# A change to a kernel

A Trainium2 kernel in raw Bass. Each change is traced through the code before it is run; then its result is given, and at the end why.

## The inputs

From the reference program:

~~~python
kernel_name = 'mk_conv_preact_d4_conv_nhwc768_r4_536b5c'
~~~

The reference program's inputs, by name, type and shape:

~~~text
x: float32 [1, 16, 16, 192]
L0_conv_qkv_w: float32 [192, 576]
L0_conv_qkv_b: float32 [576]
L0_conv_proj_w: float32 [192, 192]
L0_conv_proj_b: float32 [192]
L0_conv_rel_pos_h: float32 [31, 16]
L0_conv_rel_pos_w: float32 [31, 16]
L1_conv_wq: float32 [192, 192]
L1_conv_bq: float32 [192]
L1_conv_wk: float32 [192, 192]
L1_conv_bk: float32 [192]
L1_conv_wv: float32 [192, 192]
L1_conv_bv: float32 [192]
L1_conv_wo: float32 [192, 192]
L1_conv_bo: float32 [192]
L1_conv_attn_biases: float32 [12, 2]
L1_conv_ln1_g: float32 [192]
L1_conv_ln1_b: float32 [192]
L1_conv_ln3_g: float32 [192]
L1_conv_ln3_b: float32 [192]
L1_conv_w1: float32 [192, 768]
L1_conv_b1: float32 [768]
L1_conv_w2: float32 [768, 192]
L1_conv_b2: float32 [192]
L2_conv_registers: float32 [16, 192]
L2_conv_qkv_w: float32 [576, 192]
L2_conv_qkv_b: float32 [576]
L2_conv_out_w: float32 [192, 192]
L2_conv_out_b: float32 [192]
L3_conv_qkv_w: float32 [576, 192]
L3_conv_qkv_b: float32 [576]
L3_conv_proj_w: float32 [192, 192]
L3_conv_proj_b: float32 [192]
L3_conv_rel_pos_h: float32 [63, 16]
L3_conv_rel_pos_w: float32 [63, 16]
~~~

## The kernel

This version passes the check below. Parts that the changes do not touch are left out, as marked.

~~~python
from contextlib import ExitStack
import numpy as np
import concourse.bass as bass
from concourse import mybir
from concourse.alu_op_type import AluOpType as ALU
ACT = mybir.ActivationFunctionType
AX = mybir.AxisListType
F32 = mybir.dt.float32
F32R = mybir.dt.float32r
BF16 = mybir.dt.bfloat16
SIDE = 16
T = SIDE * SIDE
C = 192
CC = 96
NC = C // CC
HD = 16
NH = C // HD
HPC = CC // HD
P = 128
NG = 3
GH = 4
NPR = 6
DMA_WARM = (2, 3, 0, 2)
TURNS = ((0,), (1,), (2, 3), (4, 5), (6, 7), (8, 9, 10, 11))
COPIES = ((0,), (1,), (2, 3), (4, 5), (6, 7), (8, 9), (10, 11))
TURN_OF = {h: t for t, heads in enumerate(TURNS) for h in heads}
COPY_OF = {h: c for c, heads in enumerate(COPIES) for h in heads}
REG_SLOTS = (2, 6, 10)
AFTER_MAXIMA = (8, 9)
COPIED_AFTER = {1: 2, 2: 3, 4: 4, 6: 5, 7: 6}
NREG = 16
FF = 768
FM = FF // P
KEY0 = NREG
REG1 = KEY0 + T
KW = REG1 + 32
REACH = (SIDE // 2 + 3) * SIDE
WINDOW = NREG + REACH
GN_GROUP = C // 32
GN_EPS = 1e-5
LN_EPS = 1e-5
NREL = 2 * SIDE - 1
QK_SCALE = HD ** -0.5
MASKED = -2.0 ** 100
LAYERS = 4
REL_LAYERS = (0, 3)
TURNED = HD // 2 * HPC
KEYS_AT = 64
PACKED = KEYS_AT + TURNED
Q2 = NG * P
BLOCKS = 7
FREE = P - BLOCKS * HD
Q_HIGH, Q_LOW, Q_AGAIN, ROW_HIGH, COL_HIGH, ROW_LOW, COL_LOW = range(BLOCKS)
VEC = {name: 2 * n for n, name in enumerate(
    [f"bk{l}" for l in range(LAYERS)] + ["bkp"]
    + [f"{v}{l}" for l in range(LAYERS) for v in ("bq", "bo")] + ["bqp", "ln1g", "ln1b", "ln3g", "ln3b", "b2"])}
HOT_HALF = NH // 2
SCALED = ("w0", "w2", "w1", "wp", "w3")
def build(nc, a, out):
    with ExitStack() as ctx:
        def sb(name, shape, dt=F32):
            return ctx.enter_context(nc.sbuf_tensor(name, shape, dt))
        def key_column(l):
            return Q2 if l in REL_LAYERS else C
        def rows_of(stack, block, first=0, last=T):
            return stack[FREE + block:P:BLOCKS, :, first:last]
        def ps(name, shape):
            return ctx.enter_context(nc.psum_tensor(name, shape, F32))
        X = sb("X", [CC, NC, T])
        XN = sb("XN", [CC, NC, T])
        FL = sb("FL", [CC, NC, T])
        DV = sb("DV", [CC, NC, T])
        SQ = sb("SQ", [CC, NC, T])
        EPS = sb("EPS", [P, 1])
        ONES = sb("ONES", [1, P])
        VE = sb("VE", [P, 2])
        Y0 = sb("Y0", [P, 2])
        YN = sb("YN", [P, 2])
        QF = sb("QF", [CC, NC, T])
        KF = sb("KF", [CC, NC, T])
        QH = sb("QH", [CC, NC, T], F32R)
        QL = sb("QL", [CC, NC, T], F32R)
        KH = sb("KH", [CC, NC, T], F32R)
        KL = sb("KL", [CC, NC, T], F32R)
        QHL = sb("QHL", [P, NG, T], F32R)
        RF = {part: sb(f"RF{part}", [TURNED, NC, T]) for part in "qk"}
        RH = sb("RH", [P, NG, T], F32R)
        RL = sb("RL", [P, NG, T], F32R)
        QS = [sb(f"QS{i}", [P, NH, T], F32R) for i in range(2)]
        KS = sb("KS", [P, NH, KW], F32R)
        VX = sb("VX", [P, 2, NH, 32])
        VR = sb("VR", [P, NH, 32])
        PR = sb("PR", [P, NPR, 2 * T])
        PG = [sb(f"PG{i}", [P, T]) for i in range(2)]
        NM = sb("NM", [P, len(TURNS), 2, P], F32R)
        TURNED_U = sb("TURNED_U", [P, T // 32, 32])
        TURNED_O = sb("TURNED_O", [P, T // 32, 32])
        RD = sb("RD", [P, T // 32, 1])
        O = [sb(f"O{i}", [P, T]) for i in range(NG)]
        SUMS = sb("SUMS", [CC, NC, 2])
        SQUARED = sb("SQUARED", [CC, NC, T])
        GM = sb("GM", [CC, NC, 2])
        GT = sb("GT", [CC, 6, NC])
        WQKV = [sb(f"WQKV{l}", [CC, NC, key_column(l) + 2 * C]) for l in range(LAYERS)]
        WP = sb("WP", [CC, NC, NC * PACKED])
        WO = [sb(f"WO{l}", [P, NG, C]) for l in range(LAYERS)]
        VB = sb("VB", [1, LAYERS, C])
# ... lines 108 to 110 left out
        VECS = sb("VECS", [PACKED, 2 * len(VEC)])
        QBIAS = sb("QBIAS", [P, len(REL_LAYERS), NG])
        RELT = sb("RELT", [P, 4, GH * 32])
        RELH = sb("RELH", [P, 4, GH * 32], F32R)
        RELL = sb("RELL", [P, 4, GH * 32], F32R)
        ROPE = sb("ROPE", [PACKED, 2, T])
        GAVG = sb("GAVG", [CC, CC])
        ONESC = sb("ONESC", [CC, CC])
        HOT = sb("HOT", [P, T])
        PCOL = sb("PCOL", [P, 3])
        ABT = sb("ABT", [P, 2, NH])
        ABH = sb("ABH", [P, 2, NH], F32R)
        ABL = sb("ABL", [P, 2, NH])
        ABS = sb("ABS", [P, 3, NH])
        REGT = sb("REGT", [CC, NC, P])
        KRF = sb("KRF", [CC, NC, NREG])
        KRH = sb("KRH", [CC, NC, NREG], F32R)
        KRL = sb("KRL", [CC, NC, NREG], F32R)
        VRB = sb("VRB", [P, C])
        WARM = sb("WARM", [P, 512], BF16)
        IDF = sb("IDF", [P, P])
        IDR = sb("IDR", [P, P], F32R)
        RINGS = [[ps(f"RING{r}{i}", [P, 512]) for i in range(2)] for r in range(2)]
        PA = ps("PA", [P, 512])
        PB = ps("PB", [P, 512])
        PC = [ps(f"PC{i}", [P, 512]) for i in range(2)]
        def hidden(m):
            return PR[:, m // 2, m % 2 * T:(m % 2 + 1) * T]
        RING_OF = {"q": 1, "w": 1, "vr": 1, "r": 1, "e": 1, "f": 1}
        MAXIMA = [PB, RINGS[0][1], RINGS[0][0]]
        def ring_order(l):
            found = [("q", l, 0), ("w", l, 0)] if l in REL_LAYERS else []
            found += [("vr", 1, 0)] if l == 1 else []
            for h in range(NH):
                if l == 2 and h in REG_SLOTS:
                    found.append(("r", l, h // GH))
                if h not in AFTER_MAXIMA:
                    found.append(("e", l, h))
            if l == 1:
                found += [("f", l, m) for m in range(FM // 2)]
            return found
        def readers(kind, l, i):
            return {"e": [("probs", i + 1)], "r": [("reg probs", i + 1)],
                    "f": [("hid", 2 * i + 2)], "q": [("ql", NG)], "w": [("rel l", 4)], "vr": [("vr", 1)]}[kind]
        uses = [[], []]
        for l in range(LAYERS):
            for use in ring_order(l):
                uses[RING_OF[use[0]]].append(use)
        number = {use: n for ring in uses for n, use in enumerate(ring)}
        def rel_bank(l, w, b):
            if w == 0:
                return PC[b]
            return slot("w", l, 0) if b else PA
        def rel_psum(l, w, b):
            terms = rel_bank(l, w, b)[0:64, 0:NG * P]
            if w == 0:
                return terms.rearrange("p (r g c) -> p g r c", r=SIDE // 2, g=NG)
            return terms.rearrange("p (c g r) -> p g r c", c=SIDE // 2, g=NG)
        def q_psum(l, g):
            return PA[:, g * T:(g + 1) * T] if g < 2 else slot("q", l, 0)[:, 0:T]
        def chunk_psum(part, l, i):
            bank = PA if part == "q" else PB
            if l not in REL_LAYERS:
                return (PC[part == "k"] if i else bank)[0:CC, 0:T]
            return bank[0:CC, i * T:(i + 1) * T]
        def swapped_rows(part):
            return slice(KEYS_AT, PACKED) if part == "k" else slice(0, TURNED)
        def swapped_psum(i):
            return (PC[0] if i else PA)[0:PACKED, T:2 * T]
        def rel_part(tile, w, b):
            if w == 0:
                return tile[0:64, :, :].rearrange("p g (b r c) -> p b g r c", b=2, r=SIDE // 2)[:, b]
            return tile[64:128, :, :].rearrange("p g (r b c) -> p b g r c", r=SIDE, b=2)[:, b]
        def reach(l, k):
            if l != 2:
                return slice(0, T)
            return slice(T - REACH, T) if k else slice(0, REACH)
        def half(tile, l, k):
            n = REACH if l == 2 else T
            return tile[:, k * n:(k + 1) * n]
        def turn_bank(t):
            return PC[1] if t in (1, 3) else PA
        def exponents(l, h):
            return RINGS[0][h % 2] if h in AFTER_MAXIMA else slot("e", l, h)
        def slot(*use):
            return RINGS[RING_OF[use[0]]][number[use] % 2]
# ... lines 197 to 211 left out
        signals |= {"q psum": {0: NG, 1: NC, 2: NC, 3: NG}, "k psum": {0: 1, 1: NC, 2: NC, 3: 1},
                    "turned": {1: 4 * NC}, "qf": {1: NC}, "kf": {1: NC},
                    "qh": {0: NG, 1: NC, 2: NC, 3: NG}, "ql": {0: NG, 1: NC, 2: NC, 3: NG},
                    "q stack": {l: (7 if l in REL_LAYERS else 3) * 16 for l in range(LAYERS)}, "later heads": {l: 4 * 16 for l in (1, 2)}, "later keys": {l: 2 * 16 for l in (1, 2)}}
        signals |= {"x": {l: 3 * NC if l == 1 else NC for l in range(LAYERS)}, "sums": {0: 1}}
        signals |= {name: {l: count for l in REL_LAYERS} for name, count in {
            "rel psum": 4, "rel h": 4, "rel l": 4, "second heads": 4 * 16, "third heads": 4 * 16,
            "second queries": 3 * 16, "third queries": 3 * 16}.items()}
        signals |= {name: {t: count for t in (1, 3)} for name, count in {
            "ln mean": 1, "dev": 2, "sq": 2, "ln var psum": 1, "ln ve": 1, "ln ln": 1, "ln y0": 1, "ln yn": 1, "ln spread": 1, "ln t": 2, "ni": 2}.items()}
        signals |= {name: {2: NG} for name in ("reg psum", "reg probs")}
        signals |= {name: {1: 0} for name in ("kr f", "vr", "hid")}
        names += [name for name in signals if name not in names]
        sems = {name: ctx.enter_context(nc.semaphore(name.replace(" ", "_"))) for name in names}
        def sem(name):
            return sems[name]
        def upto(name, l, count):
            return sems[name], sum(c for k, c in signals[name].items() if k < l) + count
        def loaded(eng, *what):
            for name in what:
                eng.wait_ge(sem(f"{name} loaded"), 16)
        def vec(name, i, rows=slice(0, CC)):
            return VECS[rows, VEC[name] + i:VEC[name] + i + 1]
        block = ctx.enter_context(nc.Block())
        @block.sync
        def _(sync):
            def load(wanted):
                for name, tile, src in wanted:
                    dst = tile[:, :, :] if len(tile.shape) == 3 else tile[:, :]
                    sync.dma_start(dst, a[src]).then_inc(sem(f"{name} loaded"), 16)
            load(loads)
            for l in range(LAYERS):
                def move(signal, stack, src, done, count=None):
                    sync.wait_ge(*upto(signal, l, count or signals[signal][l]))
                    sync.dma_start(stack.bitcast(F32), src.bitcast(F32)).then_inc(sem(done), 16)
                queries = QS[l % 2]
                if l == 1:
                    sync.wait_ge(sem("ab rows"), NH)
                if l not in REL_LAYERS:
# ... lines 251 to 256 left out
                    continue
                def move_group(signal, block, src, g, count):
                    move(signal, rows_of(queries, block)[:, g * GH:(g + 1) * GH], src[:, g, :],
                         ("q stack", "second heads", "third heads")[g], count)
                def high_queries(g):
                    for block in (Q_AGAIN, Q_HIGH):
                        move_group("qh", block, QHL[0:64], g, g + 1)
                def low_queries(g):
                    move_group("ql", Q_LOW, QHL[64:128], g, g + 1)
# ... lines 266 to 269 left out
                for block in (Q_HIGH, Q_LOW):
                    move("kh", rows_of(KS, block, KEY0, REG1), KH[:, :, :], "k stack")
                move("kl", rows_of(KS, Q_AGAIN, KEY0, REG1), KL[:, :, :], "k stack")
                for g in range(NG):
                    for w in range(2):
                        for name, block, src in (("rel h", ROW_HIGH, RH), ("rel l", ROW_LOW, RL)):
                            move_group(name, block + w, src[64 * w:64 * w + 64], g, 2 * w + 2)
                if l == 0:
                    sync.wait_ge(*upto("third heads", 0, 4 * 16))
                    load(later_loads)
            sync.wait_ge(*upto("x", 3, 1))
            sync.dma_start(out[:, 0, :], X[:, 0, :]).then_inc(sem("stored"), 16)
            sync.wait_ge(sem("stored"), 32)
# ... lines 283 to 302 left out
            def scale_keys(name, w, first=C):
                loaded(pool, name)
                g.tensor_scalar(w[:, :, first:first + C], w[:, :, first:first + C], QK_SCALE, None, ALU.mult)\
                    .then_inc(sem("k scaled"), 1)
                pool.wait_ge(sem("k scaled"), 2 + SCALED.index(name))
# ... lines 308 to 315 left out
            def move_later_keys(l):
                pool.wait_ge(*upto("kh", l, NC))
                for block in (Q_HIGH, Q_LOW):
                    pool.dma_start(rows_of(KS, block, KEY0, REG1)[:, HPC:NH].bitcast(F32), KH[:, 1, :].bitcast(F32))\
                        .then_inc(sem("later keys"), 16)
# ... lines 321 to 368 left out
                    g.tensor_tensor(QL[:, 1, :], QF[:, 1, :], QH[:, 1, :].bitcast(F32), ALU.subtract).then_inc(sem("ql"), 1)
                    move_later_keys(1)
        @block.scalar
        def _(act):
            n = [0]
            def link(ins):
                n[0] += 1
                ins.then_inc(sem("act chain"), 1)
                act.wait_ge(sem("act chain"), n[0])
            A = nc.scalar.activation
            def rel_parts():
                loaded(act, "relt")
                A(RELH[:, :, :], RELT[:, :, :], ACT.Copy).then_inc(sem("rel hi"), 1)
            def hot_rows():
                loaded(act, "hot")
                A(KS[:, 0:HOT_HALF, KEY0:REG1], HOT[:, None, :].to_broadcast([P, HOT_HALF, T]), ACT.Copy)\
                    .then_inc(sem("hot rows"), 1)
            def register_keys():
                act.wait_ge(sem("kr psum"), 1)
                for i in range(NC):
                    A(KRF[:, i, :], RINGS[0][1][0:CC, i * NREG:(i + 1) * NREG], ACT.Identity,
                      bias=vec("bk2", i)).then_inc(sem("kr f"), 1)
            def squares(l):
                if l == 0:
                    loaded(act, "x")
                for i in range(NC):
                    if l:
                        act.wait_ge(*upto("x", l - 1, signals["x"][l - 1] - NC + i + 1))
                    A(SQUARED[:, i, :], X[:, i, :], ACT.Square, accum_out=SUMS[:, i, 1:2]).then_inc(sem("squares"), 1)
            def rsqrt_gn(l):
                act.wait_ge(*upto("ve", l, NC))
                if l == 0:
                    act.wait_ge(sem("eps"), 1)
                link(A(GT[:, 1, :], GT[:, 0, :], ACT.Ln, scale=-1.0, bias=EPS[0:CC, :]))
                A(GT[:, 2, :], GT[:, 1, :], ACT.Exp, scale=-0.5).then_inc(sem("y0"), 1)
            def layer_norm(t):
                for i in range(NC):
                    act.wait_ge(*upto("dev", t, i + 1))
                    A(SQ[:, i, :], DV[:, i, :], ACT.Square).then_inc(sem("sq"), 1)
                act.wait_ge(*upto("ln var psum", t, 1))
                A(Y0[:, :], PB[:, 0:2], ACT.Ln, bias=EPS[:, :]).then_inc(sem("ln ln"), 1)
                act.wait_ge(*upto("ln ln", t, 1))
                A(Y0[:, :], Y0[:, :], ACT.Exp, scale=-0.5).then_inc(sem("ln y0"), 1)
                g, b = ("ln1g", "ln1b") if t == 1 else ("ln3g", "ln3b")
                for i in range(NC):
                    act.wait_ge(*upto("ln t", t, i + 1))
                    A(XN[:, i, :], SQ[:, i, :], ACT.Identity, bias=vec(b, i), scale=vec(g, i))\
                        .then_inc(sem("ni"), 1)
            def k_high(l, i):
                act.wait_ge(*upto("k psum", l, i + 1 if l == 2 else 1))
                A(KH[:, i, :], chunk_psum("k", l, i), ACT.Identity, bias=vec(f"bk{l}", i)).then_inc(sem("kh"), 1)
            def move_keys(l):
                act.wait_ge(*upto("kh", l, 1))
                for block in (Q_HIGH, Q_LOW):
                    act.dma_start(rows_of(KS, block, KEY0, REG1)[:, 0:HPC].bitcast(F32), KH[:, 0, :].bitcast(F32))\
                        .then_inc(sem("k stack"), 16)
            def queries_keys(l):
                if l == 1:
                    for i in range(NC):
                        act.wait_ge(*upto("qf", 1, i + 1))
                        A(QH[:, i, :], QF[:, i, :], ACT.Copy).then_inc(sem("qh"), 1)
                        act.wait_ge(*upto("kf", 1, i + 1))
                        A(KH[:, i, :], KF[:, i, :], ACT.Copy).then_inc(sem("kh"), 1)
                        if i == 0:
                            move_keys(l)
                if l == 2:
                    for i in range(NC):
                        act.wait_ge(*upto("q psum", l, i + 1))
                        A(QH[:, i, :], chunk_psum("q", l, i), ACT.Identity, bias=vec("bq2", i))\
                            .then_inc(sem("qh"), 1)
                        k_high(l, i)
                        if i == 0:
                            move_keys(l)
                if l in REL_LAYERS:
                    if l == 0:
                        loaded(act, "qbias")
                    for g in range(NG):
                        act.wait_ge(*upto("q psum", l, max(g + 1, 2)))
                        A(QHL[:, g, :], q_psum(l, g), ACT.Identity, bias=QBIAS[:, REL_LAYERS.index(l), g:g + 1])\
                            .then_inc(sem("qh"), 1)
                if l in REL_LAYERS:
                    for i in range(NC):
                        k_high(l, i)
                    for w in range(2):
                        for b in range(2):
                            act.wait_ge(*upto("rel psum", l, 2 * w + b + 1))
                            A(rel_part(RH, w, b), rel_psum(l, w, b), ACT.Copy).then_inc(sem("rel h"), 1)
            def value_columns(l):
                act.wait_ge(*upto("v psum", l, 1))
                if l == 0:
                    act.wait_ge(sem("backgrounds"), 2)
                for c in range(2):
                    A(VX[:, c, :, 0:HD], RINGS[0][0][:, c * C:(c + 1) * C].rearrange("p (h d) -> p h d", h=NH),
                      ACT.Copy).then_inc(sem("v"), 1)
            def maxima(l, c):
                heads = COPIES[c]
                t = TURN_OF[heads[0]]
                act.wait_ge(*upto("mt psum", l, t + 1))
                A(QS[l % 2][0:GH, heads[0]:heads[-1] + 1, :], turn_bank(t)[0:GH, None, 0:T].to_broadcast([GH, len(heads), T]),
                  ACT.Copy).then_inc(sem("mt"), 1)
            def probs(l, h):
                act.wait_ge(*upto("scores", l, h + 1))
                if h >= NPR:
                    act.wait_ge(*upto("pv", l, h - NPR + 1))
                n = 2 * (REACH if l == 2 else T)
                A(PR[:, h % NPR, 0:n], exponents(l, h)[:, 0:n], ACT.Exp).then_inc(sem("probs"), 1)
            def reg_probs(l, g):
                act.wait_ge(*upto("reg psum", l, g + 1))
                if g >= 2:
                    act.wait_ge(*upto("pv", l, GH * (g - 1)))
                A(PG[g % 2][:, :], slot("r", l, g)[:, 0:T], ACT.Exp).then_inc(sem("reg probs"), 1)
            act.preload_act_table_set("natural_log_exp_and_others")
            for l in range(LAYERS):
                squares(l)
                rsqrt_gn(l)
                if l == 0:
                    hot_rows()
                    rel_parts()
                if l == 1:
                    register_keys()
                    act.wait_ge(sem("backgrounds"), 6)
                    layer_norm(1)
                queries_keys(l)
                value_columns(l)
                for c in range(2):
                    maxima(l, c)
                for h in range(NH):
                    if l == 2 and h in REG_SLOTS:
                        reg_probs(l, h // GH)
# ... lines 498 to 500 left out
                if l == 1:
# ... lines 502 to 504 left out
                    for m in range(FM):
                        act.wait_ge(sem("hid psum"), m // 2 + 1)
                        A(hidden(m), slot("f", 1, m // 2)[:, m % 2 * T:(m % 2 + 1) * T], ACT.Gelu, bias=B1[:, m:m + 1])\
                            .then_inc(sem("hid"), 1)
                    act.preload_act_table_set("natural_log_exp_and_others")
            act.wait_ge(*upto("x", 3, NC))
            act.dma_start(out[:, 1, :], X[:, 1, :]).then_inc(sem("stored"), 16)
        @block.vector
        def _(dve):
            n = [0]
            def link(ins):
                n[0] += 1
                ins.then_inc(sem("dve chain"), 1)
                dve.wait_ge(sem("dve chain"), n[0])
            V = nc.vector
            def selectors():
                dve.wait_ge(sem("ident"), 1)
                V.tensor_copy(IDR[:, :], IDF[:, :]).then_inc(sem("idr"), 1)
            def rel_parts():
                dve.wait_ge(sem("rel hi"), 1)
                V.tensor_tensor(RELL[:, :, :], RELT[:, :, :], RELH[:, :, :].bitcast(F32), ALU.subtract)\
                    .then_inc(sem("rel lo"), 1)
            def bias_cols():
                loaded(dve, "abt", "pcol")
                r = slice(0, P)
                link(V.tensor_copy(ABH[r], ABT[r]))
                link(V.tensor_tensor(ABL[r], ABT[r], ABH[r].bitcast(F32), ALU.subtract))
                link(V.tensor_scalar(ABS[r, 0:2], ABH[r].bitcast(F32), PCOL[r, 0:1], None, ALU.mult))
                link(V.scalar_tensor_tensor(out=ABS[r, 0:2], in0=ABL[r], scalar=PCOL[r, 1:2], in1=ABS[r, 0:2],
                                            op0=ALU.mult, op1=ALU.add))
                V.tensor_tensor(ABS[r, 2], ABS[r, 0], ABS[r, 1], ALU.subtract).then_inc(sem("ab cols"), 1)
            def group_norm(l, dst):
                if l == 0:
# ... lines 538 to 555 left out
            def layer_norm(t):
                dve.wait_ge(*upto("ln mean", t, 1))
                for i in range(NC):
                    V.tensor_tensor(DV[:, i, :], FL[:, i, :], PA[0:CC, 0:T], ALU.subtract)\
                        .then_inc(sem("dev"), 1)
                dve.wait_ge(*upto("ln ln", t, 1))
                V.tensor_scalar(VE[:, :], PB[:, 0:2], LN_EPS, None, ALU.add).then_inc(sem("ln ve"), 1)
                dve.wait_ge(*upto("ln ve", t, 1))
                dve.wait_ge(*upto("ln y0", t, 1))
                link(V.tensor_tensor(YN[:, :], Y0[:, :], Y0[:, :], ALU.mult))
                link(V.scalar_tensor_tensor(out=YN[:, :], in0=YN[:, :], scalar=-0.5, in1=VE[:, :],
                                            op0=ALU.mult, op1=ALU.mult))
                V.scalar_tensor_tensor(out=YN[:, :], in0=YN[:, :], scalar=1.5, in1=Y0[:, :],
                                       op0=ALU.add, op1=ALU.mult).then_inc(sem("ln yn"), 1)
                dve.wait_ge(*upto("ln spread", t, 1))
                for i in range(NC):
                    V.tensor_tensor(SQ[:, i, :], DV[:, i, :], PC[0][0:CC, 0:T], ALU.mult).then_inc(sem("ln t"), 1)
            def hi_lo(src, hi, lo, src_ready, hi_signal, hi_ready, lo_signal):
                dve.wait_ge(*src_ready)
                V.tensor_copy(hi, src).then_inc(sem(hi_signal), 1)
                dve.wait_ge(*hi_ready)
                V.tensor_tensor(lo, src, hi.bitcast(F32), ALU.subtract).then_inc(sem(lo_signal), 1)
            def rotated(part, i, dst, done):
                dve.wait_ge(*upto(f"{part} psum", 1, i + 1))
                V.scalar_tensor_tensor(out=dst[:, i, :], in0=chunk_psum(part, 1, i), scalar=vec(f"b{part}1", i),
                                       in1=ROPE[0:CC, 0, :], op0=ALU.add, op1=ALU.mult).then_inc(sem("turned"), 1)
                rows = swapped_rows(part)
                V.scalar_tensor_tensor(out=RF[part][:, i, :], in0=swapped_psum(i)[rows], scalar=vec(f"b{part}p", i, rows),
                                       in1=ROPE[rows, 1, :], op0=ALU.add, op1=ALU.mult).then_inc(sem("turned"), 1)
                if part == "k" or i == 0:
                    dve.wait_ge(sem("turned"), 4 * i + (4 if part == "k" else 2))
                    V.tensor_tensor(dst[0:TURNED, i, :], dst[0:TURNED, i, :], RF[part][:, i, :], ALU.add).then_inc(sem(done), 1)
            def rotated_low(part, i, src, hi, lo):
                dve.wait_ge(*upto(f"{part}h", 1, i + 1))
                V.tensor_tensor(lo[:, i, :], src[:, i, :], hi[:, i, :].bitcast(F32), ALU.subtract)\
                    .then_inc(sem(f"{part}l"), 1)
            def queries_keys(l):
                def low_part(lo, part, hi, bias, ready, done, i):
                    dve.wait_ge(*upto(ready, l, i + 1 if l == 2 else NC))
                    V.scalar_tensor_tensor(out=lo[:, i, :], in0=chunk_psum(part, l, i),
                                           scalar=vec(bias, i), in1=hi[:, i, :].bitcast(F32), op0=ALU.add,
                                           op1=ALU.subtract).then_inc(sem(done), 1)
                if l == 1:
                    loaded(dve, "rope")
                    for i in range(NC):
                        rotated("q", i, QF, "qf")
                        rotated("k", i, KF, "kf")
                        if i == 0:
                            dve.wait_ge(*upto("qf", 1, 1))
                            rotated_low("q", 0, QF, QH, QL)
                        rotated_low("k", i, KF, KH, KL)
                else:
                    if l == 2:
                        for i in range(NC):
                            low_part(QL, "q", QH, "bq2", "qh", "ql", i)
                            low_part(KL, "k", KH, "bk2", "kh", "kl", i)
                    else:
                        for g in range(NG):
                            dve.wait_ge(*upto("qh", l, max(g + 1, 2)))
                            V.scalar_tensor_tensor(out=QHL[64:128, g, :], in0=q_psum(l, g)[64:128],
                                                   scalar=QBIAS[64:128, REL_LAYERS.index(l), g:g + 1],
                                                   in1=QHL[64:128, g, :].bitcast(F32), op0=ALU.add, op1=ALU.subtract)\
                                .then_inc(sem("ql"), 1)
                        for i in range(NC):
                            low_part(KL, "k", KH, f"bk{l}", "kh", "kl", i)
                if l in REL_LAYERS:
                    for w in range(2):
                        for b in range(2):
                            dve.wait_ge(*upto("rel h", l, 2 * w + b + 1))
                            V.tensor_tensor(rel_part(RL, w, b), rel_psum(l, w, b), rel_part(RH, w, b).bitcast(F32),
                                            ALU.subtract).then_inc(sem("rel l"), 1)
            def maximum(l, h):
                dve.wait_ge(*upto("max psum", l, h + 1))
                n_keys = WINDOW if l == 2 else T
                V.tensor_reduce(NM[:, TURN_OF[h], :, h % GH],
                                MAXIMA[h % 3][:, 0:2 * n_keys].rearrange("p (q k) -> p q k", q=2),
                                AX.X, ALU.max, negate=True).then_inc(sem("max"), 1)
            def normalised(l, g):
                dve.wait_ge(*upto("pv", l, GH * (g + 1)))
                link(V.transpose(TURNED_U[:, :, :].rearrange("p b r -> p (b r)"), PC[g % 2][:, 0:T]))
                link(V.reciprocal(RD[:, :, :], TURNED_U[:, :, HD:HD + 1]))
                link(V.tensor_tensor(TURNED_O[:, :, :], TURNED_U[:, :, :], RD[:, :, :].to_broadcast([P, T // 32, 32]),
                                     ALU.mult))
                V.transpose(O[g][:, :], TURNED_O[:, :, :].rearrange("p b r -> p (b r)")).then_inc(sem("o"), 1)
            def hot_rows():
                loaded(dve, "hot")
                V.tensor_copy(KS[:, HOT_HALF:NH, KEY0:REG1], HOT[:, None, :].to_broadcast([P, NH - HOT_HALF, T]))\
                    .then_inc(sem("hot rows"), 1)
            def registers():
                hi_lo(KRF[:, :, :], KRH[:, :, :], KRL[:, :, :], (sem("kr f"), NC), "kr parts", (sem("kr parts"), 1),
                      "kr parts")
                dve.wait_ge(sem("vr psum"), 1)
                V.tensor_copy(VRB[:, :], slot("vr", 1, 0)[:, 0:C]).then_inc(sem("vr"), 1)
            def register_values():
                dve.wait_ge(sem("vr"), 1)
                dve.wait_ge(sem("backgrounds"), 6)
                loaded(dve, "pcol")
                for j in range(GH):
                    q = slice(32 * j, 32 * j + 32)
                    V.tensor_scalar(VR[q, j:NH:GH, 0:HD],
                                    VRB[q, :].rearrange("p (h d) -> p h d", h=NH)[:, j:NH:GH], PCOL[q, 2:3], None,
                                    ALU.mult).then_inc(sem("vr"), 1)
                    V.tensor_copy(VR[q, j:NH:GH, HD:32], PCOL[q, 2:3, None].to_broadcast([32, NG, HD]))\
                        .then_inc(sem("vr"), 1)
            selectors()
            loaded(dve, "x")
            for l in range(LAYERS):
                group_norm(l, FL if l == 1 else XN)
                if l == 0:
                    loaded(dve, "vecs")
                    hot_rows()
                    rel_parts()
                if l == 1:
                    registers()
                    layer_norm(1)
                queries_keys(l)
                if l == 0:
                    bias_cols()
                for h in range(NH):
                    maximum(l, h)
                for g in range(NG):
# ... lines 677 to 701 left out
        def _(pe):
            M = nc.tensor.matmul
            def keep_warm(bank, n):
                for _ in range(n):
                    M(bank, WARM[:, 0:P], WARM[:, :], start=True, stop=True)
            def take(*use):
                if number[use] >= 2:
                    former = uses[RING_OF[use[0]]][number[use] - 2]
                    for name, count in readers(*former):
                        pe.wait_ge(*upto(name, former[1], count))
                return slot(*use)
            def chunk_ready(ready, n_ready, k):
                pe.wait_ge(ready, n_ready - NC + k + 1)
            def project(dst, w, c0, ready, n_ready):
                for k in range(NC):
                    chunk_ready(ready, n_ready, k)
                    ins = M(dst, w[:, k, c0:c0 + CC], XN[:, k, :], start=(k == 0), stop=(k == NC - 1))
                return ins
            def relative(l, w):
# ... lines 721 to 726 left out
                for i in range(SIDE):
# ... lines 728 to 733 left out
                    if i % 8 == 7:
                        ins.then_inc(sem("rel psum"), 1)
            def value_chunk(l, c):
                s = RINGS[0][0][:, c * C:(c + 1) * C]
                for k in range(NC):
                    M(s, XN[:, k, c * P:(c + 1) * P], WQKV[l][:, k, key_column(l) + C:key_column(l) + 2 * C], start=(k == 0),
                      stop=False)
                ins = M(s, ONES[:, :], VB[0:1, l, :], start=False, stop=True)
                if c:
                    ins.then_inc(sem("v psum"), 1)
            def for_maxima(l, h):
# ... lines 745 to 749 left out
                if h == HPC and l not in REL_LAYERS:
                    pe.wait_ge(*upto("later heads", l, 4 * 16))
                    pe.wait_ge(*upto("later keys", l, 2 * 16))
                if h in (GH, 2 * GH) and l in REL_LAYERS:
                    which = "second" if h == GH else "third"
                    pe.wait_ge(*upto(f"{which} heads", l, 4 * 16))
                    pe.wait_ge(*upto(f"{which} queries", l, 3 * 16))
                for q in range(2):
# ... lines 758 to 765 left out
            def turn_maxima(l, t):
                pe.wait_ge(*upto("max", l, TURNS[t][-1] + 1))
                if t == 0:
                    pe.wait_ge(sem("idr"), 1)
                if t == 1 and l not in REL_LAYERS:
                    pe.wait_ge(*upto("kl", l, NC))
                if t >= 2:
                    former = TURNS[t - 1 if t == len(TURNS) - 1 else t - 2]
                    pe.wait_ge(*upto("mt", l, COPY_OF[former[-1]] + 1))
                for q in range(2):
                    ins = M(turn_bank(t)[:, q * P:(q + 1) * P], NM[:, t, q, :], IDR[:, :], start=True, stop=True)
                ins.then_inc(sem("mt psum"), 1)
            def reg_scores(l, g):
                s = take("r", l, g)
                pe.wait_ge(*upto("mt", l, COPY_OF[GH * g + GH - 1] + 1))
                for j in range(GH):
                    dst = s[32 * j:32 * j + 32, 0:T]
                    ins = M(dst, KS[:, GH * g + j, REG1:KW].bitcast(F32), QS[l % 2][:, GH * g + j, :].bitcast(F32),
                            start=True, stop=True)
                ins.then_inc(sem("reg psum"), 1)
            def scores(l, h):
                if h in AFTER_MAXIMA:
                    pe.wait_ge(*upto("max", l, NH))
                    s = exponents(l, h)
                else:
                    s = take("e", l, h)
                pe.wait_ge(*upto("mt", l, COPY_OF[h] + 1))
                for k in range(2):
                    ins = M(half(s, l, k), KS[:, h, KEY0 + k * P:KEY0 + (k + 1) * P], QS[l % 2][:, h, reach(l, k)],
                            start=True, stop=True)
                ins.then_inc(sem("scores"), 1)
            def values(l, first, k):
# ... lines 798 to 800 left out
                if first == 0:
                    pe.wait_ge(*upto("v", l, 2))
                    if l == 2:
                        pe.wait_ge(sem("vr"), 1 + 2 * GH)
                if first % GH == 0 and g >= 2:
                    pe.wait_ge(*upto("o", l, g - 1))
                if first % GH == 0 and l == 2:
                    pe.wait_ge(*upto("reg probs", l, g + 1))
                def columns(h):
                    return PC[g % 2][32 * (h % GH):32 * (h % GH) + 32, 0:T]
# ... lines 811 to 818 left out
            def out_project(l, g):
                if g == 0:
                    loaded(pe, f"wo{l}")
                pe.wait_ge(*upto("o", l, g + 1))
                for m in range(NC):
                    ins = M(PB[0:CC, m * T:(m + 1) * T], WO[l][:, g, m * CC:(m + 1) * CC], O[g][:, :],
                            start=(g == 0 and m == 0), stop=(g == NG - 1), skip_group_check=True)
                if g == NG - 1:
                    ins.then_inc(sem("y psum"), 1)
            def register_keys():
                s = RINGS[0][1]
                loaded(pe, "w2", "regt")
                pe.wait_ge(sem("k scaled"), 2 + SCALED.index("w2"))
                for m in range(NC):
                    for k in range(NC):
                        ins = M(s[0:CC, m * NREG:(m + 1) * NREG], WQKV[2][:, k, C + m * CC:C + (m + 1) * CC],
                                REGT[:, k, 0:NREG], start=(k == 0), stop=(k == NC - 1))
                ins.then_inc(sem("kr psum"), 1)
            def register_values():
                s = take("vr", 1, 0)
                for k in range(NC):
                    M(s[:, 0:C], REGT[:, k, :], WQKV[2][:, k, 2 * C:3 * C], start=(k == 0), stop=False)
                ins = M(s[:, 0:C], ONES[:, :], VB[0:1, 2, :], start=False, stop=True)
                ins.then_inc(sem("vr psum"), 1)
            def layer_norm(t, free, ready, n_ready):
                for k in range(NC):
                    chunk_ready(ready, n_ready, k)
                    ins = M(PA[0:CC, 0:T], ONESC[:, :], FL[:, k, :], start=(k == 0), stop=(k == NC - 1))
                ins.then_inc(sem("ln mean"), 1)
                keep_warm(free, 4)
                for k in range(NC):
                    pe.wait_ge(*upto("sq", t, k + 1))
                    for q in range(2):
                        ins = M(PB[:, q:q + 1], SQ[:, k, q * P:(q + 1) * P], ONESC[:, 0:1], start=(k == 0 and q == 0),
                                stop=(k == NC - 1), skip_group_check=True)
                ins.then_inc(sem("ln var psum"), 1)
                keep_warm(free, 5)
                pe.wait_ge(*upto("ln yn", t, 1))
                for q in range(2):
                    ins = M(PC[0][0:CC, q * P:(q + 1) * P], YN[:, q:q + 1].to_broadcast([P, CC]), IDF[:, :], start=True, stop=True)
                ins.then_inc(sem("ln spread"), 1)
                keep_warm(free, 4)
            pe.wait_ge(sem("warm"), 1)
            for l in range(LAYERS):
                free = RINGS[0][0][:, :]
                if l:
                    pe.wait_ge(*upto("probs", l - 1, max(AFTER_MAXIMA) + 1))
                keep_warm(free, (7, 3, 8, 8)[l])
                if l == 1:
                    register_keys()
                if l == 0:
                    loaded(pe, "gavg")
                if l == 0:
                    pe.wait_ge(sem("sums"), 1)
                else:
                    pe.wait_ge(*upto("x", l - 1, signals["x"][l - 1]))
                pe.wait_ge(*upto("squares", l, NC))
                M(PA[0:CC, 0:2 * NC], GAVG[:, :], SUMS[:, :, :], start=True, stop=True)\
                    .then_inc(sem("gstats"), 1)
                if l == 1:
                    register_values()
                keep_warm(free, 2 if l == 1 else 7)
                ready = upto("xn", l, NC)
                if l == 1:
                    pe.wait_ge(sem("backgrounds"), 6)
                    pe.wait_ge(sem("kr f"), NC)
                    layer_norm(1, free, *ready)
                    ready = upto("ni", 1, NC)
                loaded(pe, f"w{l}")
                if l in REL_LAYERS:
                    for g in range(NG):
                        dst = q_psum(l, g) if g < 2 else take("q", l, 0)[:, 0:T]
                        for k in range(NC):
                            chunk_ready(*ready, k)
# ... lines 893 to 921 left out
                if l == 0:
                    pe.wait_ge(sem("one rows"), 16)
                    pe.wait_ge(sem("zero rows"), 1)
                    pe.wait_ge(sem("backgrounds"), 4)
                if l == 1:
                    pe.wait_ge(sem("ab rows"), NH)
                if l >= 2:
                    pe.wait_ge(sem("rows clear"), l - 1)
                if l == 2:
                    pe.wait_ge(sem("mask rows"), 4 * 16)
                    pe.wait_ge(sem("kr stack"), 12 * 16)
                pe.wait_ge(*upto("kl", l, NC if l in REL_LAYERS else 1))
                keep_warm(PB[:, :], DMA_WARM[l])
# ... lines 935 to 1005 left out
                        pe.wait_ge(sem("hid"), c + 1)
# ... lines 1007 to 1010 left out
def layouts(inp):
    f32 = np.float32
    heads = np.arange(NH)
# ... lines 1014 to 1018 left out
    def qk_order(l, w):
        by_head = (order_rel, order_turned, order, order_rel)[l]
        q = w[..., np.tile(order2, (1, 2)).reshape(Q2)] if l in REL_LAYERS else w[..., by_head]
        k = w[..., C + by_head]
        return np.concatenate([q, k, w[..., 2 * C:]], -1)
    def chunks(w):
        return np.ascontiguousarray(w.reshape(NC, CC, -1).transpose(1, 0, 2))
    def column(v):
        return v.reshape(NC, CC).T
    def by_quadrant(w):
        padded = np.zeros((NG, GH, 32, C), f32)
        padded[:, :, :HD] = w.reshape(NG, GH, HD, C)
        return np.ascontiguousarray(padded.transpose(1, 2, 0, 3).reshape(P, NG, C))
    def swapped(w):
        return w.reshape(*w.shape[:-1], NH, 2, HD // 2)[..., ::-1, :].reshape(w.shape)
    def toeplitz(rel):
        t = np.zeros((2, HD, GH, 32, GH), f32)
        for j in range(GH):
            t[:, :, j, :NREL, j] = rel[:NREL][::-1].T
        return t.reshape(P, GH * 32)
    L = {k: np.asarray(v) for k, v in inp.items()}
# ... lines 1040 to 1047 left out
    def packed(q, k):
        both = np.zeros((*q.shape[:-1], NC, PACKED), f32)
        for w, first in ((q, 0), (k, KEYS_AT)):
            turned = swapped(w)[..., order_turned].reshape(*w.shape[:-1], NC, CC)[..., :TURNED]
            both[..., first:first + TURNED] = turned
        return both
# ... lines 1054 to 1068 left out
    block = [slice(FREE + b, P, BLOCKS) for b in range(BLOCKS)]
# ... lines 1070 to 1093 left out
    regt = np.zeros((CC, NC, GH, 32), f32)
# ... lines 1095 to 1107 left out
def kernel(**inputs):
    import concourse.bacc as bacc
    from concourse.bass_utils import run_bass_kernel_spmd
    nc = bacc.Bacc("TRN2", target_bir_lowering=False, num_devices=1)
    arrays = layouts(inputs)
    args = {name: nc.dram_tensor(f"in_{name}", v.shape, F32, kind="ExternalInput").ap() for name, v in arrays.items()}
    out = nc.dram_tensor("out_xT", (CC, NC, T), F32, kind="ExternalOutput").ap()
    build(nc, args, out)
    r = run_bass_kernel_spmd(nc, [{f"in_{name}": v for name, v in arrays.items()}], core_ids=[0])
    got = r.results[0]["out_xT"]
    return got.transpose(2, 1, 0).reshape(1, SIDE, SIDE, C)
~~~

## The check

Each version is built for the chip and then run in the instruction-level simulator with its race detector on. The run must end, and the outputs must be finite and agree with the reference within bounds. A version can fail by a data race, a semaphore race, a deadlock, NaN or inf, wrong values, a read of memory that it has not written, or a refusal by the build. The simulator fills memory that was never written with NaN and refuses most reads of bytes that still belong to an earlier tile.

## Change 1, to the kernel above

~~~diff
--- before.py
+++ after.py
@@ -20,12 +20,13 @@
 NG = 3
 GH = 4
 NPR = 6
-DMA_WARM = (2, 3, 0, 2)
+DMA_WARM = (5, 3, 0, 1)
 TURNS = ((0,), (1,), (2, 3), (4, 5), (6, 7), (8, 9, 10, 11))
 COPIES = ((0,), (1,), (2, 3), (4, 5), (6, 7), (8, 9), (10, 11))
 TURN_OF = {h: t for t, heads in enumerate(TURNS) for h in heads}
 COPY_OF = {h: c for c, heads in enumerate(COPIES) for h in heads}
 REG_SLOTS = (2, 6, 10)
+REL_PARTS = ((0, 0, slice(0, NG)), (0, 1, slice(0, NG)), (1, 0, slice(0, NG)), (1, 1, slice(0, 1)), (1, 1, slice(1, NG)))
 AFTER_MAXIMA = (8, 9)
 COPIED_AFTER = {1: 2, 2: 3, 4: 4, 6: 5, 7: 6}
 NREG = 16
@@ -92,7 +93,7 @@
         VR = sb("VR", [P, NH, 32])
         PR = sb("PR", [P, NPR, 2 * T])
         PG = [sb(f"PG{i}", [P, T]) for i in range(2)]
-        NM = sb("NM", [P, len(TURNS), 2, P], F32R)
+        NM = sb("NM", [P, len(TURNS), 2, 32], F32R)
         TURNED_U = sb("TURNED_U", [P, T // 32, 32])
         TURNED_O = sb("TURNED_O", [P, T // 32, 32])
         RD = sb("RD", [P, T // 32, 1])
@@ -151,7 +152,7 @@
             return found
         def readers(kind, l, i):
             return {"e": [("probs", i + 1)], "r": [("reg probs", i + 1)],
-                    "f": [("hid", 2 * i + 2)], "q": [("ql", NG)], "w": [("rel l", 4)], "vr": [("vr", 1)]}[kind]
+                    "f": [("hid", 2 * i + 2)], "q": [("ql", NG)], "w": [("rel l", len(REL_PARTS))], "vr": [("vr", 1)]}[kind]
         uses = [[], []]
         for l in range(LAYERS):
             for use in ring_order(l):
@@ -215,7 +216,7 @@
                     "q stack": {l: (7 if l in REL_LAYERS else 3) * 16 for l in range(LAYERS)}, "later heads": {l: 4 * 16 for l in (1, 2)}, "later keys": {l: 2 * 16 for l in (1, 2)}}
         signals |= {"x": {l: 3 * NC if l == 1 else NC for l in range(LAYERS)}, "sums": {0: 1}}
         signals |= {name: {l: count for l in REL_LAYERS} for name, count in {
-            "rel psum": 4, "rel h": 4, "rel l": 4, "second heads": 4 * 16, "third heads": 4 * 16,
+            "rel psum": 4, "rel h": len(REL_PARTS), "rel l": len(REL_PARTS), "second heads": 4 * 16, "third heads": 4 * 16,
             "second queries": 3 * 16, "third queries": 3 * 16}.items()}
         signals |= {name: {t: count for t in (1, 3)} for name, count in {
             "ln mean": 1, "dev": 2, "sq": 2, "ln var psum": 1, "ln ve": 1, "ln ln": 1, "ln y0": 1, "ln yn": 1, "ln spread": 1, "ln t": 2, "ni": 2}.items()}
@@ -273,7 +274,7 @@
                 for g in range(NG):
                     for w in range(2):
                         for name, block, src in (("rel h", ROW_HIGH, RH), ("rel l", ROW_LOW, RL)):
-                            move_group(name, block + w, src[64 * w:64 * w + 64], g, 2 * w + 2)
+                            move_group(name, block + w, src[64 * w:64 * w + 64], g, (4 if g == 0 else 5) if w else 2)
                 if l == 0:
                     sync.wait_ge(*upto("third heads", 0, 4 * 16))
                     load(later_loads)
@@ -449,10 +450,11 @@
                 if l in REL_LAYERS:
                     for i in range(NC):
                         k_high(l, i)
-                    for w in range(2):
-                        for b in range(2):
-                            act.wait_ge(*upto("rel psum", l, 2 * w + b + 1))
-                            A(rel_part(RH, w, b), rel_psum(l, w, b), ACT.Copy).then_inc(sem("rel h"), 1)
+                    for w, b, groups in REL_PARTS:
+                        act.wait_ge(*upto("rel psum", l, 2 * w + b + 1))
+                        if groups.start:
+                            act.wait_ge(*upto("rel l", l, len(REL_PARTS) - 1))
+                        A(rel_part(RH, w, b)[:, groups], rel_psum(l, w, b)[:, groups], ACT.Copy).then_inc(sem("rel h"), 1)
             def value_columns(l):
                 act.wait_ge(*upto("v psum", l, 1))
                 if l == 0:
@@ -485,9 +487,9 @@
                     hot_rows()
                     rel_parts()
                 if l == 1:
-                    register_keys()
                     act.wait_ge(sem("backgrounds"), 6)
                     layer_norm(1)
+                    register_keys()
                 queries_keys(l)
                 value_columns(l)
                 for c in range(2):
@@ -619,11 +621,10 @@
                         for i in range(NC):
                             low_part(KL, "k", KH, f"bk{l}", "kh", "kl", i)
                 if l in REL_LAYERS:
-                    for w in range(2):
-                        for b in range(2):
-                            dve.wait_ge(*upto("rel h", l, 2 * w + b + 1))
-                            V.tensor_tensor(rel_part(RL, w, b), rel_psum(l, w, b), rel_part(RH, w, b).bitcast(F32),
-                                            ALU.subtract).then_inc(sem("rel l"), 1)
+                    for n_part, (w, b, groups) in enumerate(REL_PARTS):
+                        dve.wait_ge(*upto("rel h", l, n_part + 1))
+                        V.tensor_tensor(rel_part(RL, w, b)[:, groups], rel_psum(l, w, b)[:, groups],
+                                        rel_part(RH, w, b)[:, groups].bitcast(F32), ALU.subtract).then_inc(sem("rel l"), 1)
             def maximum(l, h):
                 dve.wait_ge(*upto("max psum", l, h + 1))
                 n_keys = WINDOW if l == 2 else T
@@ -666,8 +667,8 @@
                     hot_rows()
                     rel_parts()
                 if l == 1:
+                    layer_norm(1)
                     registers()
-                    layer_norm(1)
                 queries_keys(l)
                 if l == 0:
                     bias_cols()
@@ -773,7 +774,7 @@
                     former = TURNS[t - 1 if t == len(TURNS) - 1 else t - 2]
                     pe.wait_ge(*upto("mt", l, COPY_OF[former[-1]] + 1))
                 for q in range(2):
-                    ins = M(turn_bank(t)[:, q * P:(q + 1) * P], NM[:, t, q, :], IDR[:, :], start=True, stop=True)
+                    ins = M(turn_bank(t)[0:32, q * P:(q + 1) * P], NM[:, t, q, :], IDR[:, :], start=True, stop=True)
                 ins.then_inc(sem("mt psum"), 1)
             def reg_scores(l, g):
                 s = take("r", l, g)
@@ -827,7 +828,6 @@
                     ins.then_inc(sem("y psum"), 1)
             def register_keys():
                 s = RINGS[0][1]
-                loaded(pe, "w2", "regt")
                 pe.wait_ge(sem("k scaled"), 2 + SCALED.index("w2"))
                 for m in range(NC):
                     for k in range(NC):
@@ -835,6 +835,7 @@
                                 REGT[:, k, 0:NREG], start=(k == 0), stop=(k == NC - 1))
                 ins.then_inc(sem("kr psum"), 1)
             def register_values():
+                loaded(pe, "w2", "regt")
                 s = take("vr", 1, 0)
                 for k in range(NC):
                     M(s[:, 0:C], REGT[:, k, :], WQKV[2][:, k, 2 * C:3 * C], start=(k == 0), stop=False)
@@ -857,15 +858,13 @@
                 for q in range(2):
                     ins = M(PC[0][0:CC, q * P:(q + 1) * P], YN[:, q:q + 1].to_broadcast([P, CC]), IDF[:, :], start=True, stop=True)
                 ins.then_inc(sem("ln spread"), 1)
-                keep_warm(free, 4)
+                keep_warm(free, 4 if t == 3 else 1)
             pe.wait_ge(sem("warm"), 1)
             for l in range(LAYERS):
                 free = RINGS[0][0][:, :]
                 if l:
                     pe.wait_ge(*upto("probs", l - 1, max(AFTER_MAXIMA) + 1))
-                keep_warm(free, (7, 3, 8, 8)[l])
-                if l == 1:
-                    register_keys()
+                keep_warm(free, (7, 6, 8, 8)[l])
                 if l == 0:
                     loaded(pe, "gavg")
                 if l == 0:
@@ -875,14 +874,15 @@
                 pe.wait_ge(*upto("squares", l, NC))
                 M(PA[0:CC, 0:2 * NC], GAVG[:, :], SUMS[:, :, :], start=True, stop=True)\
                     .then_inc(sem("gstats"), 1)
+                keep_warm(free, 2 if l == 1 else 7)
                 if l == 1:
                     register_values()
-                keep_warm(free, 2 if l == 1 else 7)
+                    keep_warm(free, 2)
                 ready = upto("xn", l, NC)
                 if l == 1:
                     pe.wait_ge(sem("backgrounds"), 6)
-                    pe.wait_ge(sem("kr f"), NC)
                     layer_norm(1, free, *ready)
+                    register_keys()
                     ready = upto("ni", 1, NC)
                 loaded(pe, f"w{l}")
                 if l in REL_LAYERS:
@@ -925,6 +925,7 @@
                     pe.wait_ge(sem("backgrounds"), 4)
                 if l == 1:
                     pe.wait_ge(sem("ab rows"), NH)
+                    pe.wait_ge(sem("kr f"), NC)
                 if l >= 2:
                     pe.wait_ge(sem("rows clear"), l - 1)
                 if l == 2:
~~~

### Trace

1. Hunks in order.
 - `DMA_WARM` becomes `(5, 3, 0, 1)`: matmul counts into PB.
 - `REL_PARTS`: five triples, splitting bank (1,1) by group.
 - `NM`: last dimension 128 becomes 32.
 - `readers["w"]`, `signals["rel h"]`, `signals["rel l"]`: 4 becomes 5.
 - Sync `move_group`: counts 2, then 4 for g=0 or 5 otherwise.
 - ACT and DVE rel loops run over `REL_PARTS`, with one new ACT wait on "rel l".
 - ACT, DVE and PE: layer 1 register keys move behind `layer_norm(1)`.
 - `turn_maxima`: output rows 0:32.
 - `loaded(pe, "w2", "regt")` moves into `register_values`.
 - Warm counts change, and the "kr f" wait moves to just before the layer 1 score section.

2. Warm counts. `keep_warm(PB[:, :], DMA_WARM[l])` follows `pe.wait_ge(*upto("kl", l, NC if l in REL_LAYERS else 1))`. For l=0 and l=3 that is all of kl. Each kl step follows kh and is the last reader of its PB half, so five or one dummy matmuls hit a free bank. The other warm counts target `RINGS[0][0]`, whose previous reader, exponentials of head 8, is covered by `probs >= 10` at the top of the layer. The new `keep_warm(free, 2)` after `register_values` uses the same bank before any value chunk is written there.

3. NM. `maximum` writes `NM[:, TURN_OF[h], :, h % GH]`, columns 0 to 3, inside 32. In the turn, lhsT is [128, 32] and IDR [128, 128], so the output is [32, 128], matching `turn_bank(t)[0:32, q*P:(q+1)*P]`. `maxima` reads only `[0:GH, ..., 0:T]`, rows 0 to 3. Columns not written by a turn (turn 0 writes column 0 only) need a fill from the Pool part; that code is left out and unchanged, and such columns lay in the old tile too. float32r at output partition 0 with 32 columns: the start is column tile 0, which is legal.

4. Does writing only quadrant 0 leave stale written-bits that `values` depends on in PC[1]? The Trainium skill's PSUM page says a first matmul clears bits over the bank in the quadrants it writes, so quadrants 1 to 3 of PC[1] are no longer cleared by the turns. `values` is partly left out, but it uses `PC[g % 2]`, and PC[0] (g=0, g=2) never received a turn, being only `PC[1] if t in (1, 3) else PA`. One code path serves both banks, so it cannot lean on the turn's clearing.

5. Rel loops by hand, l=0.
 - ACT part 1 (0,0) waits rel psum 1, part 2 waits 2, part 3 (1,0) waits 3, part 4 (1,1, group 0) waits 4.
 - Part 5 has `groups.start` 1, so it waits rel psum 4 and `rel l` 4.
 - DVE part n waits rel h n and then increments rel l.
 - ACT part 5 needs DVE part 4, which needs ACT part 4; DVE part 5 needs ACT part 5. The chain is linear, with no cycle.

6. Bank collision on (1,1)? Both engines now visit slot w twice. ACT part 4 finishes before DVE part 4 starts (rel h 4), DVE part 4 before ACT part 5 (rel l 4), and ACT part 5 before DVE part 5. The added wait is exactly what separates ACT and DVE there. The other parts use PC[0], PC[1] and PA, one visit per engine in order.

7. Shapes. `rel_part` yields p g r c after `[:, b]`, and `rel_psum` yields p g r c. `[:, groups]` slices g on both, giving [64, 1, 16 or 8, 8 or 16] or [64, 2, ...] alike on both sides. DVE has one PSUM input and one SBUF input.

8. DMA counts. w=0 needs parts 1 and 2: count 2. w=1, g=0 needs part 3 and group 0 of (1,1): count 4. g=1 and g=2 need part 5: count 5. While group 0 of RH[64:128] is moved, ACT writes groups 1 and 2 only; RL likewise. In layer 3, `upto` adds the five of layer 0, matching the new signal totals.

9. PE's wait for `q stack` of layer 0 may now be met with rel l at 4. Which banks would scoring touch if DVE part 5 still read slot w? Maxima use PB, RINGS[0][1] and RINGS[0][0]; turns use PA (finished at rel l 3) and PC[1] (finished at 2). Ring 1: q is use 0, w use 1, e head 0 use 2 (waits ql), e head 1 use 3, whose former is w, waiting `("rel l", 5)`. The reuse of that bank is guarded by the updated count. Heads 4 to 11 wait for their second and third head DMAs, which wait for part 5.

10. Register keys, PE. `register_values` now comes first: it waits for w2 and regt loaded, then reads `WQKV[2][:, k, 2*C:3*C]`. It no longer follows the "k scaled" wait; can Pool's scaling collide with it? `scale_keys` writes columns C to 2C per chunk, key_column(2) being C; 2C to 3C is disjoint. VB and ONES were already read by PE in layer 0. `register_keys` keeps its "k scaled" wait and runs later on the same queue, so the loads are already waited for.

11. RINGS[0][1]. Its previous reader, head 9's exponential, is covered by probs 10. `register_keys` writes it after "ln spread"; ACT reads it after `kr psum`. The next printed writer is `for_maxima` head 1 (`MAXIMA[1]`), behind the new `pe.wait_ge(sem("kr f"), NC)` before the score section. Layer 1's printed projection banks are PA, PB and PC, and value chunks go to RINGS[0][0]; lines 893 to 921 are left out.

12. Cycles in layer 1.
 - PE: gstats, register_values, ln mean, var, spread, register_keys, projections, kr f wait.
 - ACT: sq, ln ln, y0, ni, kr f, then queries and keys.
 - DVE: dev, ve, yn, ln t, then kr parts (waits kr f), vr (waits vr psum), then rotated.
 - ACT's kr f waits kr psum, which follows spread, which waits only for DVE's yn. The old `kr f` wait ahead of the PE norm is gone, as it must be, since its producer now comes later.
 - DVE waiting for kr f before rotating is met, because ACT's register_keys precedes its own wait for qf.

13. Other engines' consumers of "kr parts" are not printed. A Pool or sync queue waiting for it ahead of work that the norm needs (backgrounds 6, for instance) would close a cycle. Nothing printed shows that; layer 2's PE waits for "kr stack" only at its own score section. `vr` 1 still precedes the reuse of its slot by e head 1 of layer 1, which waits for it. The bias column `bk2` comes from VECS, already used by ACT.

14. Weighing. No printed line yields a fault. The riskiest new access is the split reading of slot w; ACT's wait for rel l 4 and the `len(REL_PARTS)` reader count close it. The remaining doubt lies in the unseen Pool order around kr parts. The forecast is that the version passes.

Verdict before the run: it passes the check (chance of passing: 87 in 100).

### Result

The version passed the check.

## Why change 1 passed

A near version failed with a data race:

~~~text
PsumBankConflict: PSUM bank conflict (core 0): DVE READ(RING11) and the earlier Activation READ(RING11) both use PSUM bank 3, partitions 0-31, and nothing orders them: the earlier instruction is Activation instruction #16 and engine DVE is only synchronized with Activation instructions through #15.
Prior Instruction I-348 : ACT Activation wait:S[rel_psum]>=4 out=[dt.float32r@RH_set+49416:[[768, 64], [16, 32], [1, 8]]] in=[dt.float32@RING11_set+16:[[512, 64], [1, 32], [48, 8]], 0, 1, 0] func=ActivationFunctionType.Copy  update:S[rel_h]++1
[cut]
~~~

From that version to this one:

~~~diff
--- before.py
+++ after.py
@@ -453,4 +453,6 @@
                     for w, b, groups in REL_PARTS:
                         act.wait_ge(*upto("rel psum", l, 2 * w + b + 1))
+                        if groups.start:
+                            act.wait_ge(*upto("rel l", l, len(REL_PARTS) - 1))
                         A(rel_part(RH, w, b)[:, groups], rel_psum(l, w, b)[:, groups], ACT.Copy).then_inc(sem("rel h"), 1)
             def value_columns(l):
@@ -827,5 +829,4 @@
             def register_keys():
                 s = RINGS[0][1]
-                loaded(pe, "w2", "regt")
                 pe.wait_ge(sem("k scaled"), 2 + SCALED.index("w2"))
                 for m in range(NC):
@@ -835,4 +836,5 @@
                 ins.then_inc(sem("kr psum"), 1)
             def register_values():
+                loaded(pe, "w2", "regt")
                 s = take("vr", 1, 0)
                 for k in range(NC):
~~~

The change most easily breaks in bank (1,1) of the relative terms, which is now visited twice by each reading engine. After ACT's part 4 increments `rel h` to 4, DVE's part 4 may read the slot w bank. Without the added wait, ACT's part 5 has nothing to hold it there, since its `rel psum` wait is the same 4. The line that holds it is `act.wait_ge(*upto("rel l", l, len(REL_PARTS) - 1))`: `rel l` at 4 means DVE's part 4 has finished.

The near version lacked that wait; it also had PE's wait for `w2` and `regt` in `register_keys`, which this message does not concern. Its message reports two reads of PSUM bank 3, tensor RING11. The prior instruction, I-348, waits only for `rel_psum` at 4 and starts at offset +16 with 32 entries of 8 columns, which is groups 1 and 2 of (1,1): part 5. DVE was synchronized with Activation only through #15, and I-348 is #16. The DVE instruction is cut from the message; #15 is ACT's part 4, directly before part 5 on its queue, so it is DVE's part 4, whose wait is `rel h` at 4.

The rule comes from the message and from the Trainium skill's PSUM page: two engines on one bank and quadrant collide, reads against reads included. The old code read each bank once per engine, with ACT's increment ahead of DVE's read.

On a chip. No chip run of this version is shown, and a pass in the simulator leaves that open.

The trace in hindsight. The forecast was right. Step 6 decided it: the added wait puts DVE part 4 before ACT part 5, and the near version's message confirms that danger.

Step 7 is false in "[64, 1, 16 or 8, 8 or 16] or [64, 2, ...]". Slices of one or two groups occur only at w=1, so they are [64, 1, 16, 8] and [64, 2, 16, 8]; the full slices hold three groups, [64, 3, 8, 16] or [64, 3, 16, 8].

Steps 3, 4, 9, 11 and 13 leaned on left-out lines: the NM fill, `values`, `for_maxima`, PE lines and the other engines' consumers of "kr parts". The pass settles those doubts for the simulator only.

To carry over. When one PSUM read by two engines in sequence is split into parts within the same bank and quadrant, and the second engine may start on an earlier part before the first engine has read the later one, check that the first engine's later part waits for the second engine's earlier part, even though both only read and their columns are disjoint.
